# A change to a kernel

A Trainium2 kernel in raw Bass. Each change is traced through the code before it is run; then its result is given, and at the end why.

## The inputs

From the reference program:

~~~python
kernel_name = 'mk_vit_tower_d1_tok_img1024_r4_81ce07'
~~~

The reference program's inputs, by name, type and shape:

~~~text
x: float32 [8, 64, 64, 64]
L0_tok_w1: float32 [256, 1024]
L0_tok_b1: float32 [1024]
L0_tok_w2: float32 [1024, 256]
L0_tok_b2: float32 [256]
L0_tok_gamma: float32 [256]
L0_tok_beta: float32 [256]
L0_attn_in_proj_w: float32 [1288, 256]
L0_attn_conv_w: float32 [768, 1, 4]
L0_attn_conv_b: float32 [768]
L0_attn_norm_w: float32 [512]
L0_attn_out_proj_w: float32 [256, 512]
L0_attn_dt_bias: float32 [8]
L0_attn_A_log: float32 [8]
L0_attn_D_param: float32 [8]
L0_ffn_ln_gamma: float32 [256]
L0_ffn_ln_beta: float32 [256]
L0_ffn_fc1_q: int32 [256, 1024]
L0_ffn_fc1_scales: float32 [2, 1024]
L0_ffn_fc1_bias: float32 [1024]
L0_ffn_fc2_q: int32 [1024, 256]
L0_ffn_fc2_scales: float32 [8, 256]
L0_ffn_fc2_bias: float32 [256]
~~~

## The kernel

This version passes the check below. Parts that the changes do not touch are left out, as marked.

~~~python
from contextlib import ExitStack
import concourse.bass as bass
from concourse import mybir
ALU = mybir.AluOpType
ACT = mybir.ActivationFunctionType
F32 = mybir.dt.float32
F32R = mybir.dt.float32r
I32 = mybir.dt.int32
P = 128
EPS = 1e-5
class Count:
    def __init__(self, loop, per, extra):
# ... lines 13 to 30 left out
def at(value):
    return value.loop.register(value) if isinstance(value, Count) else value
def vit_tower(nc, x, tok_w1, tok_b1, tok_w2, tok_b2, tok_gamma, tok_beta, in_proj_w, conv_w, conv_b,
              norm_w, out_proj_w, dt_bias, A_log, D_param, ln_gamma, ln_beta, fc1_q, fc1_scales,
              fc1_bias, fc2_q, fc2_scales, fc2_bias, out):
    B, CIN, HH, WW = x.shape
    HR, WR = HH // 2, WW // 2
    L = HR * WR
    HID = tok_w1.shape[1]
    DM = tok_w2.shape[1]
    NH = dt_bias.shape[0]
    DI = out_proj_w.shape[1]
    HD = DI // NH
    NS = (conv_w.shape[0] - DI) // 2
    TAPS = conv_w.shape[2]
    HALO = TAPS - 1
    E_ALL = in_proj_w.shape[0]
    T = 2 * P
    TILES = B * L // T
    PER_B = L // T
    ROWS = T // WR
    NT = HID // P
    KM = DM // P
    KI = DI // P
    NCV = conv_w.shape[0] // P
    RING = 4
    assert CIN * 4 == 2 * P and KM == 2 and NS == P and PER_B == 4 and fc1_q.shape[1] == HID
    ctx = ExitStack()
    with ctx:
# ... lines 60 to 64 left out
        w2 = [sb(f"w2_{p}", [P, NT, DM], F32R) for p in ("hi", "lo")]
        win = [sb(f"win_{p}", [P, KM, E_ALL], F32R) for p in ("hi", "lo")]
        wout = [sb(f"wout_{p}", [P, KI, DM], F32R) for p in ("hi", "lo")]
        f1 = [sb(f"f1_{p}", [P, KM, HID], F32R) for p in ("hi", "lo")]
        f2 = [sb(f"f2_{p}", [P, NT, DM], F32R) for p in ("hi", "lo")]
        ident = sb("ident", [P, P])
        ident4 = sb("ident4", [P, 4, P])
        zeros = sb("zeros", [P, P])
        notfirst = sb("notfirst", [P, 1])
        b1c = sb("b1c", [P, NT])
        fcb = sb("fcb", [P, NT])
        fcb_raw = sb("fcb_raw", [P, NT])
        fcb_part = sb("fcb_part", [P, NT])
        cw = sb("cw", [P, NCV, TAPS])
# ... lines 79 to 92 left out
        hfull = sb("hfull", [P, RING, T])
        ffull = sb("ffull", [P, RING, T])
        hid = [sb(f"hid_{p}", [P, NT, T], F32R) for p in ("hi", "lo")]
# ... lines 96 to 98 left out
        uT = [sb(f"uT_{p}", [P, KM, T], F32R) for p in ("hi", "lo")]
        raw = sb("raw", [P, NCV, HALO + T])
        acc = sb("acc", [P, 3, T])
# ... lines 102 to 109 left out
        dec = sb("dec", [P, 2, NH])
        decz = sb("decz", [P, 2, 2, NH])
        pT = sb("pT", [2 * NH, P])
        pp = sb("pp", [P, 2, 2, 2, NH])
# ... lines 114 to 119 left out
        S = sb("S", [P, DI])
# ... lines 121 to 127 left out
        res = sb("res", [P, 2, 2, DM])
        f = sb("f", [P, 2, DM])
        fT = [sb(f"fT_{p}", [P, KM, T], F32R) for p in ("hi", "lo")]
        ob = sb("ob", [P, 2, DM])
# ... lines 132 to 141 left out
        wide = [bank("wide0"), bank("wide1")]
        tmb = bank("tmb")
        trb = bank("trb")
        bcb = bank("bcb")
        yib = bank("yib")
        yxb = bank("yxb")
# ... lines 148 to 164 left out
        tok1_done = sem("tok1_done")
        gelu_done = sem("gelu_done")
        tok_hi = sem("tok_hi")
        tok_lo = sem("tok_lo")
        tok2_done = sem("tok2_done")
        y_stats = sem("y_stats")
# ... lines 171 to 174 left out
        uT_done = sem("uT_done")
        uT_hi = sem("uT_hi")
        uT_lo = sem("uT_lo")
        xbc_done = sem("xbc_done")
        halo_ready = sem("halo_ready")
        raw_done = sem("raw_done")
        tap0_done = sem("tap0_done")
        taps = sem("taps")
        xc_done = sem("xc_done")
        z_done = sem("z_done")
        sz_done = sem("sz_done")
        dt_done = sem("dt_done")
        dt_act = sem("dt_act")
        dt_vec = sem("dt_vec")
        decT_done = sem("decT_done")
        pT_done = sem("pT_done")
        ppT_done = sem("ppT_done")
        pp_done = sem("pp_done")
# ... lines 193 to 196 left out
        xtm_done = sem("xtm_done")
# ... lines 198 to 201 left out
        xdt_done = sem("xdt_done")
        xd_done = sem("xd_done")
        xw_done = sem("xw_done")
        yinter_done = sem("yinter_done")
        yintra_done = sem("yintra_done")
        ds_done = sem("ds_done")
        s_decayed = sem("s_decayed")
        s_done = sem("s_done")
        ya_done = sem("ya_done")
# ... lines 211 to 221 left out
        yT_lo = sem("yT_lo")
        outp_done = sem("outp_done")
        h2_stats = sem("h2_stats")
        x3_stats = sem("x3_stats")
        x3_done = sem("x3_done")
        f_done = sem("f_done")
        res_steps = sem("res_steps")
        fT_done = sem("fT_done")
        fT_hi = sem("fT_hi")
        fT_lo = sem("fT_lo")
        fc1_done = sem("fc1_done")
        silu_done = sem("silu_done")
        fc_hi = sem("fc_hi")
        fc_lo = sem("fc_lo")
        fc2_done = sem("fc2_done")
        out_ready = sem("out_ready")
        out_stored = [sem("out_stored0"), sem("out_stored1")]
        def wait(eng, s, value):
            if not (isinstance(value, int) and value <= 0):
                eng.wait_ge(s, at(value))
        def passed(eng):
            eng.sem_inc(waits_passed, 1)
# ... lines 244 to 255 left out
        def known(k, test):
            return test(k) if isinstance(k, int) else True
        def has_next(k):
            return known(k, lambda i: i + 1 < TILES)
        def has_scan(k):
            return known(k, lambda i: 0 <= i < TILES)
        def has_prev(k):
            return known(k, lambda i: i >= 1)
# ... lines 264 to 407 left out
        def _(pool):
# ... lines 409 to 421 left out
            def scale_x(k, q, c):
                g, par = 2 * k + c, q % 2
                pool.wait_ge(xtm_done, at(g + 1))
# ... lines 425 to 435 stand in the diff
                                   ALU.mult).then_inc(xw_done, 1)
# ... lines 437 to 442 stand in the diff
            def gate(k, c):
                g = 2 * k + c
                pool.wait_ge(yb_done, at(g + 1))
                pool.wait_ge(xd_done, at(g + 1))
                pool.tensor_tensor(yb[:, c, :], yb[:, c, :], xtm[:, :], ALU.add).then_inc(y_steps, 1)
# ... lines 448 to 450 left out
            def inverse_rms(k, c):
                g = 2 * k + c
                pool.wait_ge(msq_done, at(g + 1))
                pool.tensor_tensor(yr[:, c:c + 1], msq[:, c:c + 1], mhalf[:, :], ALU.pow).then_inc(yr_done, 1)
# ... lines 455 to 461 left out
            def std_h2(k, c):
                g = 2 * k + c
                inverse_std(2, c, h2_stats, 5 * g + 5, pow_h2, 2 * g)
            def std_x3(k, c):
                g = 2 * k + c
                inverse_std(3, c, x3_stats, 4 * g + 4, pow_x3, 2 * g)
# ... lines 468 to 470 left out
            def std_h1(j, c):
                g = 2 * j + c
                inverse_std(1, c, h1_stats, 4 * g + 4, pow_h1, 2 * g)
# ... lines 474 to 480 left out
            def affine(j, q, c):
                g, par = 2 * j + c, q % 2
# ... lines 483 to 487 left out
            def halo(j, q):
                wait(pool, taps, 3 * NCV * j)
                passed(pool)
                if q % PER_B == 0:
                    pool.memset(raw[:, :, 0:HALO], 0.0).then_inc(halo_ready, 1)
                else:
                    pool.tensor_copy(raw[:, :, 0:HALO], raw[:, :, T:T + HALO]).then_inc(halo_ready, 1)
            def step(k, q):
                j, i = k + 1, k - 1
# ... lines 497 to 507 stand in the diff
                    gate(k, 0)
                if has_next(k):
# ... lines 510 to 531 stand in the diff
        @block.scalar
        def _(act):
            act.wait_ge(const_loaded, at(16 * len(CONSTS)))
            act.activation(expa[:, :, :], alog[:, :, :], ACT.Exp).then_inc(expa_ready, 1)
            for n, (kind, i) in enumerate(LOADS):
                for p, (hi, lo) in enumerate(parts(kind, i)):
# ... lines 538 to 546 left out
            def split_x(j, q):
                act.wait_ge(x_loaded[q % 2], at(32 * count_pairs(j, q)))
                wait(act, tok1_done, NT * j)
                act.activation(xs[0][:, :, :], xin[q % 2][:, :].rearrange("p (t b) -> p b t", b=2),
                               ACT.Copy).then_inc(xs_hi, 1)
            def x_and_b(k, c):
                g = 2 * k + c
                act.wait_ge(xT_done, at(g + 1))
                wait(act, y_steps, 2 * g - 1)
                act.activation(xtm[:, :], trb[:, :], ACT.Copy).then_inc(xtm_done, 1)
                act.wait_ge(bT_done, at(g + 1))
                wait(act, ds_done, g)
                act.activation(btm[:, :], yib[:, 0:NS], ACT.Copy).then_inc(btm_done, 1)
            def y_turned(k, c):
                g = 2 * k + c
                act.wait_ge(yT_done, at(g + 1))
                wait(act, outp_done, g)
                act.activation(yT[0][:, :, :], trb[:, :].rearrange("p (k t) -> p k t", t=P),
                               ACT.Copy).then_inc(yT_hi, 1)
# ... lines 566 to 568 left out
            def norm_x3(k, c):
                g = 2 * k + c
                act.wait_ge(pow_h2, at(2 * g + 2))
                wait(act, res_steps, 2 * g - 3)
                normalise(x3[:, c, :], h2[:, c, :], 2, c).then_inc(x3_done, 1)
            def norm_f(k, c):
                g = 2 * k + c
                act.wait_ge(pow_x3, at(2 * g + 2))
                wait(act, fT_done, k)
                normalise(f[:, c, :], x3[:, c, :], 3, c).then_inc(f_done, 1)
            def norm_y(j, c):
                g = 2 * j + c
                act.wait_ge(pow_y, at(2 * g + 2))
                normalise(ytok[:, c, :], ytok[:, c, :], 0, c).then_inc(norm1_done, 1)
            def norm_u(j, q, c):
                g = 2 * j + c
                act.wait_ge(pow_h1, at(2 * g + 2))
                wait(act, uT_done, j)
                normalise(u[:, c, :], h1[:, q % 2, c, :], 1, c).then_inc(u_done, 1)
            def square(k, c):
                g = 2 * k + c
                act.wait_ge(y_steps, at(2 * g + 2))
# ... lines 591 to 597 stand in the diff
                        wait(act, lo_done, NT * i + n + 1 - RING)
# ... lines 599 to 647 stand in the diff
                if has_next(k):
                    act.wait_ge(uT_done, at(j + 1))
# ... lines 650 to 655 stand in the diff
                        act.wait_ge(xbc_done, at(m + 1))
                        act.activation(raw[:, n, HALO:HALO + T], wide[n % 2][:, 0:T], ACT.Copy).then_inc(raw_done, 1)
                        wait(act, xc_done, m - 2)
                        act.activation(acc[:, n % 3, :], wide[n % 2][:, 0:T], ACT.Identity,
# ... lines 660 to 675 stand in the diff
                    act.wait_ge(dt_act, at(4 * j + 1))
                    act.activation(dex[:, :, :], dab[:, :, :], ACT.Exp, scale=-1.0).then_inc(dt_act, 1)
# ... lines 678 to 686 stand in the diff
                    wait(act, xT_done, 2 * j)
                    wait(act, bT_done, 2 * j)
                    wait(act, yinter_done, 2 * j)
                act.activation(xc[:, n, :], acc[:, n % 3, :], ACT.Silu).then_inc(xc_done, 1)
# ... lines 691 to 695 left out
        def _(pe):
            def product(dst, pairs):
                n = len(pairs)
                for m, (lhs, rhs) in enumerate(pairs):
                    pe.matmul(dst, lhs[0], rhs[0], start=(m == 0), stop=False)
                    pe.matmul(dst, lhs[0], rhs[1], start=False, stop=False)
                    last = pe.matmul(dst, lhs[1], rhs[0], start=False, stop=(m == n - 1))
                return last
            pe.wait_ge(ident_ready, 9)
            for n, (kind, i) in enumerate(LOADS):
# ... lines 706 to 725 left out
                elif kind == "f1":
                    pe.wait_ge(dequant, at(IN_FC.index(n) + 1))
                    for t in range(NT):
                        last = pe.matmul(tmb[:, i * NT + t:i * NT + t + 1], stage[n % 2][:, t * P:(t + 1) * P],
                                         lnb[:, i:i + 1], start=True, stop=True)
                    last.then_inc(beta_product, 1)
            def prepare(k, q, c):
                g, par, t = 2 * k + c, q % 2, slice(c * P, (c + 1) * P)
# ... lines 734 to 741 left out
                for n in range(KI):
                    last = pe.transpose(trb[:, n * P:(n + 1) * P], xc[:, n, t], ident[:, :])
                last.then_inc(xT_done, 1)
                wait(pe, yb_done, g)
                pe.transpose(yib[:, 0:NS], xc[:, KI, t], ident[:, :]).then_inc(bT_done, 1)
# ... lines 747 to 753 stand in the diff
                wait(pe, scan_done, 2 * g + half)
                for h in range(4):
                    col = decz[:, par, c, half * 4 + h:half * 4 + h + 1]
                    last = pe.transpose(bcb[:, h * P:(h + 1) * P], col.to_broadcast([P, P]), ident[:, :])
                last.then_inc(bcast_done, 1)
# ... lines 759 to 765 stand in the diff
                for h in range(NH):
                    if h % 4 == 0:
                        pe.wait_ge(mask_done, at(2 * g + h // 4 + 1))
                    last = pe.matmul(yib[:, h * HD:(h + 1) * HD], dmat[:, h, :], xdt[:, h * HD:(h + 1) * HD],
# ... lines 770 to 773 left out
            def turn_y(k, c):
                g = 2 * k + c
                pe.wait_ge(y_steps, at(2 * g + 2))
                for n in range(KI):
                    last = pe.transpose(trb[:, n * P:(n + 1) * P], yb[:, c, n * P:(n + 1) * P], ident[:, :])
                last.then_inc(yT_done, 1)
            def out_proj(k, c):
                g = 2 * k + c
# ... lines 782 to 791 stand in the diff
                    if has_next(k):
                        if n >= 2:
                            pe.wait_ge(gelu_done, at(NT * j + n - 1))
                        else:
# ... lines 796 to 841 stand in the diff
                        if n >= 2:
                            pe.wait_ge(silu_done, at(NT * i + n - 1))
                        elif has_next(k):
                            pe.wait_ge(gelu_done, at(NT * j + NT + n - 1))
                        elif has_scan(k):
                            pe.wait_ge(sz_done, 2 * k + n + 1)
                        else:
# ... lines 849 to 922 stand in the diff
        @block.vector
        def _(dve):
            dve.wait_ge(const_loaded, at(16 * len(CONSTS)))
            dve.tensor_scalar(fb2[:, :], fb2[:, :], 0.5, None, ALU.mult).then_inc(const_ready, 1)
# ... lines 927 to 942 left out
            def split_x(j, q):
                dve.wait_ge(xs_hi, at(j + 1))
                dve.tensor_tensor(xs[1][:, :, :], xin[q % 2][:, :].rearrange("p (t b) -> p b t", b=2),
                                  xs[0][:, :, :], ALU.subtract).then_inc(xs_lo, 1)
# ... lines 947 to 959 left out
            def mask(k, c, half):
# ... lines 961 to 965 left out
                dve.tensor_tensor(dmat[:, hs, :], dmat[:, hs, :], dsb[:, 0:P].unsqueeze(1).to_broadcast([P, 4, P]),
                                  ALU.mult).then_inc(mask_done, 1)
            def y_lo(k, c):
                dve.wait_ge(yT_hi, at(2 * k + c + 1))
                dve.tensor_tensor(yT[1][:, :, :], trb[:, :].rearrange("p (k t) -> p k t", t=P), yT[0][:, :, :],
                                  ALU.subtract).then_inc(yT_lo, 1)
# ... lines 972 to 977 stand in the diff
                                  ALU.mult).then_inc(ya_done, 1)
                dve.wait_ge(ya_done, at(g + 1))
                dve.wait_ge(yintra_done, at(g + 1))
                dve.tensor_tensor(yb[:, c, :], yb[:, c, :], yib[:, :], ALU.add).then_inc(yb_done, 1)
            def state(k, q, c):
# ... lines 983 to 1010 left out
            def stats_x3(k, c):
                g = 2 * k + c
                dve.wait_ge(x3_done, at(g + 1))
                moments(x3[:, c, :], 3, c, x3_stats, 4 * g)
            def stats_y(j, c):
# ... lines 1016 to 1019 left out
                dve.wait_ge(y_stats, at(5 * g + 1))
                moments(ytok[:, c, :], 0, c, y_stats, 5 * g + 1)
            def stats_h1(j, q, c):
                g, par = 2 * j + c, q % 2
                dve.wait_ge(h1_steps, at(2 * g + 2))
# ... lines 1025 to 1041 stand in the diff
                if has_next(k):
# ... lines 1043 to 1114 stand in the diff
                                         op0=ALU.max, op1=ALU.add).then_inc(dt_vec, 1)
                dve.wait_ge(dt_vec, at(4 * j + 2))
                dve.tensor_tensor(da[:, :, :], dtt[:, par, :, :], expa[:, :, :], ALU.mult).then_inc(dt_vec, 1)
# ... lines 1118 to 1131 stand in the diff
        'L0_attn_in_proj_w', 'L0_attn_conv_w', 'L0_attn_conv_b', 'L0_attn_norm_w', 'L0_attn_out_proj_w',
        'L0_attn_dt_bias', 'L0_attn_A_log', 'L0_attn_D_param', 'L0_ffn_ln_gamma', 'L0_ffn_ln_beta',
# ... lines 1134 to 1154 left out
~~~

## The check

Each version is built for the chip and then run in the instruction-level simulator with its race detector on. The run must end, and the outputs must be finite and agree with the reference within bounds. A version can fail by a data race, a semaphore race, a deadlock, NaN or inf, wrong values, a read of memory that it has not written, or a refusal by the build. The simulator fills memory that was never written with NaN and refuses most reads of bytes that still belong to an earlier tile.

## Change 1, to the kernel above

~~~diff
--- before.py
+++ after.py
@@ -425,11 +425,14 @@
                 wait(pool, yintra_done, g)
                 pool.tensor_tensor(heads(xdt[:, :]), heads(xtm[:, :]), per_head(dtt[:, par, c, :]),
                                    ALU.mult).then_inc(xdt_done, 1)
+            def skip_x(k, c):
+                g = 2 * k + c
                 pool.wait_ge(xdt_done, at(g + 1))
                 pool.tensor_tensor(heads(xtm[:, :]), heads(xtm[:, :]), per_head(dpar[:, :]),
                                    ALU.mult).then_inc(xd_done, 1)
             def decay_x(k, c):
                 g = 2 * k + c
+                pool.wait_ge(xdt_done, at(g + 1))
                 pool.wait_ge(dlast_done, at(2 * g + 2))
                 wait(pool, ds_done, g)
                 pool.tensor_tensor(heads(xw[:, :]), heads(xdt[:, :]), per_head(dlast[:, :]),
@@ -437,6 +440,7 @@
             def decay_state(k, q, c):
                 g, par = 2 * k + c, q % 2
                 pool.wait_ge(yinter_done, at(g + 1))
+                pool.wait_ge(pp_done, at(k + 1))
                 wait(pool, s_done, g)
                 pool.tensor_tensor(heads(S[:, :]), heads(S[:, :]), per_head(pp[:, par, 1, c, :]),
                                    ALU.mult).then_inc(s_decayed, 1)
@@ -497,11 +501,11 @@
                 if has_scan(k):
                     scale_x(k, q, 0)
                 if has_prev(k):
-                    std_h2(i, 1)
+                    std_x3(i, 1)
                 if has_scan(k):
                     decay_x(k, 0)
+                    skip_x(k, 0)
                 if has_prev(k):
-                    std_x3(i, 1)
                     residual(i, q - 1, 1)
                 if has_scan(k):
                     decay_state(k, q, 0)
@@ -510,22 +514,28 @@
                     halo(j, q + 1)
                     std_y(j, 0)
                     affine(j, q + 1, 0)
+                if has_scan(k):
+                    inverse_rms(k, 0)
+                if has_next(k):
                     std_y(j, 1)
+                if has_scan(k):
+                    scale_x(k, q, 1)
+                if has_next(k):
+                    std_h1(j, 0)
                     affine(j, q + 1, 1)
                 if has_scan(k):
-                    inverse_rms(k, 0)
-                    scale_x(k, q, 1)
                     std_h2(k, 0)
                 if has_next(k):
-                    std_h1(j, 0)
                     std_h1(j, 1)
                 if has_scan(k):
                     decay_x(k, 1)
+                    skip_x(k, 1)
                     std_x3(k, 0)
                     decay_state(k, q, 1)
                     gate(k, 1)
                     residual(k, q, 0)
                     inverse_rms(k, 1)
+                    std_h2(k, 1)
             pool.wait_ge(const_ready, at(1))
             pool.wait_ge(dequant, at(len(IN_FC)))
             steps(pool, step)
@@ -591,7 +601,7 @@
                 wait(act, sq_done, g)
                 wait(act, msq_done, g - 1)
                 act.activation(sq[:, :], yb[:, c, :], ACT.Square, accum_out=ssum[:, c:c + 1]).then_inc(sq_done, 1)
-            def hidden(i, func, bias, done, full, full_done, hi_done, lo_done, between):
+            def hidden(i, func, bias, done, full, full_done, hi_done, lo_done, hid_free, between):
                 for n in range(NT + 1):
                     if n < NT:
                         act.wait_ge(done, at(NT * i + n + 1))
@@ -599,49 +609,48 @@
                         act.activation(full[:, n % RING, :], wide[n % 2][:, 0:T], func,
                                        bias=bias[:, n:n + 1]).then_inc(full_done, 1)
                     if n >= 1:
+                        if n == 1:
+                            wait(act, *hid_free)
                         act.wait_ge(full_done, at(NT * i + n))
                         act.activation(hid[0][:, n - 1, :], full[:, (n - 1) % RING, :], ACT.Copy).then_inc(hi_done, 1)
                     between(n)
             def step(k, q):
                 j, i = k + 1, k - 1
                 def in_tok1(n):
-                    if has_prev(k) and n == 2:
-                        norm_x3(i, 1)
-                    if has_prev(k) and n == 6:
+                    if has_scan(k) and n == 1:
+                        x_and_b(k, 0)
+                    if has_prev(k) and n == 4:
                         norm_f(i, 1)
                 def in_fc1(n):
-                    if has_scan(k) and n == 1:
+                    if has_next(k) and n in (0, 4):
+                        norm_u(j, q + 1, n // 4)
+                    if has_scan(k) and n == 3:
                         norm_x3(k, 0)
-                    if has_next(k) and n in (3, 4):
-                        norm_u(j, q + 1, n - 3)
-                    if has_scan(k) and n == 6:
-                        norm_f(k, 0)
-                if has_scan(k):
-                    x_and_b(k, 0)
-                if has_next(k):
-                    wait(act, fc2_done, 2 * (j - 2))
-                    hidden(j, ACT.Gelu, b1c, tok1_done, hfull, gelu_done, tok_hi, tok_lo, in_tok1)
+                if has_next(k):
+                    hidden(j, ACT.Gelu, b1c, tok1_done, hfull, gelu_done, tok_hi, tok_lo,
+                           (fc2_done, 2 * (j - 2)), in_tok1)
                 else:
                     for n in range(NT):
                         in_tok1(n)
                 if has_scan(k):
                     square(k, 0)
-                if has_next(k):
-                    norm_y(j, 0)
-                    norm_y(j, 1)
-                if has_scan(k):
                     y_turned(k, 0)
-                    x_and_b(k, 1)
                 if has_prev(k):
                     act.wait_ge(fT_done, at(i + 1))
                     wait(act, fc1_done, NT * i)
-                    act.activation(fT[0][:, :, :], trb[:, :].rearrange("p (k t) -> p k t", t=T),
+                    act.activation(fT[0][:, :, :], yxb[:, :].rearrange("p (k t) -> p k t", t=T),
                                    ACT.Copy).then_inc(fT_hi, 1)
-                    if has_next(k):
-                        act.wait_ge(tok2_done, at(2 * j + 2))
-                    else:
-                        act.wait_ge(fc2_done, 2 * i)
-                    hidden(i, ACT.Silu, fcb, fc1_done, ffull, silu_done, fc_hi, fc_lo, in_fc1)
+                if has_next(k):
+                    norm_y(j, 0)
+                if has_scan(k):
+                    x_and_b(k, 1)
+                if has_next(k):
+                    norm_y(j, 1)
+                if known(k, lambda i: i + 2 < TILES):
+                    split_x(k + 2, q + 2)
+                if has_prev(k):
+                    hidden(i, ACT.Silu, fcb, fc1_done, ffull, silu_done, fc_hi, fc_lo,
+                           (tok2_done, 2 * j + 2) if has_next(k) else (fc2_done, 2 * i), in_fc1)
                 else:
                     for n in range(NT):
                         in_fc1(n)
@@ -650,6 +659,11 @@
                     wait(act, dt_done, j)
                     act.activation(uT[0][:, :, :], trb[:, :].rearrange("p (k t) -> p k t", t=T),
                                    ACT.Copy).then_inc(uT_hi, 1)
+                if has_scan(k):
+                    square(k, 1)
+                    norm_f(k, 0)
+                    y_turned(k, 1)
+                if has_next(k):
                     act.wait_ge(halo_ready, at(j + 1))
                     for n in range(NCV):
                         m = NCV * j + n
@@ -660,16 +674,15 @@
                                        scale=cw[:, n, HALO:TAPS], bias=cb[:, n:n + 1]).then_inc(tap0_done, 1)
                         if n >= 2:
                             conv_silu(k, j, n - 2)
-                    for n in range(NCV - 2, NCV):
-                        conv_silu(k, j, n)
                     for c in range(2):
                         act.wait_ge(z_done, at(2 * j + c + 1))
                         wait(act, y_steps, 4 * j - 2 + 2 * c)
                         act.activation(sz[:, c, :], wide[c][:, :], ACT.Silu).then_inc(sz_done, 1)
                 if has_scan(k):
-                    square(k, 1)
-                    y_turned(k, 1)
-                if has_next(k):
+                    norm_x3(k, 1)
+                if has_next(k):
+                    for n in range(NCV - 2, NCV):
+                        conv_silu(k, j, n)
                     act.preload_act_table_set("natural_log_exp_and_others")
                     act.wait_ge(dt_vec, at(4 * j + 1))
                     act.activation(dab[:, :, :], dtr[:, :, :], ACT.Abs).then_inc(dt_act, 1)
@@ -678,9 +691,8 @@
                     act.wait_ge(dt_act, at(4 * j + 2))
                     act.activation(dln[:, :, :], dex[:, :, :], ACT.Ln, bias=1.0).then_inc(dt_act, 1)
                     act.wait_ge(dt_vec, at(4 * j + 3))
+                    wait(act, decT_done, j)
                     act.activation(dec[:, :, :], da[:, :, :], ACT.Exp, scale=-1.0).then_inc(dt_act, 1)
-                if known(k, lambda i: i + 2 < TILES):
-                    split_x(k + 2, q + 2)
             def conv_silu(k, j, n):
                 act.wait_ge(taps, at(3 * (NCV * j + n - n % 2) + 2 * HALO - 1 + n % 2))
                 if n == 0:
@@ -747,7 +759,7 @@
                 wait(pe, s_done, g)
                 pe.matmul(dsb[:, 0:P], xc[:, KI, t], xc[:, KI + 1, t], start=True, stop=True).then_inc(bc_done, 1)
                 if c == 0:
-                    pe.wait_ge(pp_done, at(k + 1))
+                    pe.wait_ge(dt_vec, at(4 * k + 4))
                 spread(k, q, c, 0)
             def spread(k, q, c, half):
                 g, par = 2 * k + c, q % 2
@@ -759,7 +771,10 @@
             def scan_products(k, c):
                 g, t = 2 * k + c, slice(c * P, (c + 1) * P)
                 wait(pe, s_done, g)
-                wait(pe, ya_done, g)
+                if c == 1 and has_prev(k):
+                    pe.wait_ge(fT_lo, at(k))
+                else:
+                    wait(pe, ya_done, g)
                 pe.matmul(yxb[:, :], xc[:, KI + 1, t], S[:, :], start=True, stop=True).then_inc(yinter_done, 1)
                 pe.wait_ge(xdt_done, at(g + 1))
                 pe.wait_ge(btm_done, at(g + 1))
@@ -782,10 +797,52 @@
                 pe.wait_ge(yT_lo, at(g + 1))
                 product(tmb[:, 0:DM], [([w[:, n, :] for w in yT], [w[:, n, :] for w in wout])
                                        for n in range(KI)]).then_inc(outp_done, 1)
+            def turn_decays(k):
+                if known(k, lambda m: m >= 2):
+                    pe.wait_ge(out_ready, at(2 * k - 2))
+                else:
+                    pe.wait_ge(h2_stats if k == 1 else y_stats, 6)
+                pe.transpose(tmb[0:2 * NH, 0:P], dec[:, :, :].rearrange("p c h -> p (c h)"),
+                             ident[:, :]).then_inc(decT_done, 1)
+            def turn_products(k):
+                pe.wait_ge(pT_done, at(k + 1))
+                passed(pe)
+                pe.transpose(tmb[:, P:P + 2 * NH], pT[:, :], ident[0:2 * NH, 0:2 * NH])
+                pe.transpose(tmb[:, P + 2 * NH:P + 4 * NH], pT[:, P - 1:P].to_broadcast([2 * NH, P]),
+                             ident[0:2 * NH, 0:2 * NH]).then_inc(ppT_done, 1)
+            def tok2(j, c):
+                for m in range(NT):
+                    pe.wait_ge(tok_lo, at(NT * j + m + 1))
+                    last = product_part(tmb[:, 0:DM], hid, w2, m, c)
+                last.then_inc(tok2_done, 1)
+            def fc2(i, c):
+                for m in range(NT):
+                    pe.wait_ge(fc_lo, at(NT * i + m + 1))
+                    last = product_part(tmb[:, 0:DM], hid, f2, m, c)
+                last.then_inc(fc2_done, 1)
+            def product_part(dst, lhs, rhs, m, c):
+                for o, (a, b) in enumerate(((0, 0), (0, 1), (1, 0))):
+                    last = pe.matmul(dst, lhs[a][:, m, c * P:(c + 1) * P], rhs[b][:, m, :],
+                                     start=(m == 0 and o == 0), stop=(m == NT - 1 and o == 2))
+                return last
+            def turn_pair(dst, src):
+                for n in range(KM):
+                    for c in range(2):
+                        last = pe.transpose(dst[:, n * T + c * P:n * T + (c + 1) * P], src[:, c, n * P:(n + 1) * P],
+                                            ident[:, :])
+                return last
+            def channels(k, j, n):
+                if n >= 2:
+                    pe.wait_ge(tap0_done, at(NCV * j + n - 1))
+                elif has_prev(k):
+                    pe.wait_ge(silu_done, at(NT * (k - 1) + NT + n - 1))
+                else:
+                    pe.wait_ge(gelu_done, at(NT * j + NT + n - 1))
+                e = DI + n * P
+                product(wide[n % 2][:, 0:T], [([w[:, m, e:e + P] for w in win], [v[:, m, :] for v in uT])
+                                              for m in range(KM)]).then_inc(xbc_done, 1)
             def step(k, q):
                 j, i = k + 1, k - 1
-                if has_scan(k):
-                    prepare(k, q, 0)
                 if has_next(k):
                     pe.wait_ge(xs_lo, at(j + 1))
                 for n in range(NT):
@@ -796,46 +853,39 @@
                             wait(pe, sz_done, 2 * j + n - 1)
                         product(wide[n % 2][:, 0:T], [([w[:, m, n * P:(n + 1) * P] for w in w1], [v[:, m, :] for v in xs])
                                                       for m in range(KM)]).then_inc(tok1_done, 1)
-                    if has_scan(k) and n == 3:
-                        spread(k, q, 0, 1)
+                    if has_scan(k):
+                        if n == 1:
+                            prepare(k, q, 0)
+                        if n == 3:
+                            turn_decays(k)
+                        if n == 4:
+                            spread(k, q, 0, 1)
+                        if n == 5:
+                            turn_products(k)
                 if has_scan(k):
                     scan_products(k, 0)
                 if has_next(k):
-                    for c in range(2):
-                        if c == 1:
-                            pe.wait_ge(y_stats, at(10 * j + 1))
-                        elif known(k, lambda m: m >= 2):
-                            pe.wait_ge(out_ready, at(2 * i))
-                        elif has_scan(k):
-                            pe.wait_ge(h2_stats if k == 1 else y_stats, 6)
-                        for m in range(NT):
-                            pe.wait_ge(tok_lo, at(NT * j + m + 1))
-                            lhs = [v[:, m, c * P:(c + 1) * P] for v in hid]
-                            for o, (a, b) in enumerate(((0, 0), (0, 1), (1, 0))):
-                                last = pe.matmul(tmb[:, 0:DM], lhs[a], w2[b][:, m, :],
-                                                 start=(m == 0 and o == 0), stop=(m == NT - 1 and o == 2))
-                        last.then_inc(tok2_done, 1)
+                    if has_scan(k):
+                        pe.wait_ge(pp_done, at(k + 1))
+                    tok2(j, 0)
                 if has_scan(k):
                     pe.wait_ge(xtm_done, at(2 * k + 1))
                     turn_y(k, 0)
+                if has_prev(k):
+                    pe.wait_ge(ya_done, at(2 * k + 1) if has_scan(k) else 2 * TILES)
+                    pe.wait_ge(f_done, at(2 * i + 2))
+                    turn_pair(yxb, f).then_inc(fT_done, 1)
+                if has_next(k):
+                    pe.wait_ge(y_stats, at(10 * j + 1))
+                    tok2(j, 1)
+                if has_scan(k):
+                    prepare(k, q, 1)
                     if has_next(k):
                         pe.wait_ge(y_stats, at(10 * j + 6))
                     else:
-                        pe.wait_ge(out_ready, 2 * i)
+                        pe.wait_ge(pp_done, k + 1)
                     out_proj(k, 0)
-                if has_scan(k):
-                    prepare(k, q, 1)
                 if has_prev(k):
-                    if has_scan(k):
-                        pe.wait_ge(xtm_done, at(2 * k + 2))
-                    else:
-                        pe.wait_ge(yT_lo, at(2 * TILES))
-                    pe.wait_ge(f_done, at(2 * i + 2))
-                    for n in range(KM):
-                        for c in range(2):
-                            last = pe.transpose(trb[:, n * T + c * P:n * T + (c + 1) * P], f[:, c, n * P:(n + 1) * P],
-                                                ident[:, :])
-                    last.then_inc(fT_done, 1)
                     pe.wait_ge(fT_lo, at(i + 1))
                 for n in range(NT):
                     if has_prev(k):
@@ -849,74 +899,59 @@
                             pe.wait_ge(silu_done, NT * i + n - 1)
                         product(wide[n % 2][:, 0:T], [([w[:, m, n * P:(n + 1) * P] for w in f1], [v[:, m, :] for v in fT])
                                                       for m in range(KM)]).then_inc(fc1_done, 1)
-                    if has_scan(k) and n == 3:
+                    if has_scan(k) and n == 2:
                         spread(k, q, 1, 1)
                 if has_scan(k):
                     scan_products(k, 1)
                 if has_next(k):
                     pe.wait_ge(u_done, at(2 * j + 2))
+                    if has_scan(k):
+                        pe.wait_ge(xtm_done, at(2 * k + 2))
+                    turn_pair(trb, u).then_inc(uT_done, 1)
+                if has_prev(k):
+                    if has_scan(k):
+                        pe.wait_ge(h2_stats, at(10 * k + 1))
+                    else:
+                        pe.wait_ge(out_ready, 2 * i)
+                    fc2(i, 0)
+                if has_next(k):
+                    pe.wait_ge(uT_lo, at(j + 1))
+                    channels(k, j, 0)
+                if has_scan(k):
+                    if has_next(k):
+                        pe.wait_ge(uT_lo, at(j + 1))
+                    else:
+                        pe.wait_ge(xtm_done, 2 * k + 2)
+                    turn_y(k, 1)
+                if has_next(k):
+                    channels(k, j, 1)
+                    channels(k, j, 2)
+                if has_scan(k):
                     if has_prev(k):
-                        pe.wait_ge(fT_lo, at(i + 1))
-                    elif has_scan(k):
-                        pe.wait_ge(xtm_done, 2)
-                    for n in range(KM):
-                        for c in range(2):
-                            last = pe.transpose(trb[:, n * T + c * P:n * T + (c + 1) * P], u[:, c, n * P:(n + 1) * P],
-                                                ident[:, :])
-                    last.then_inc(uT_done, 1)
-                    pe.wait_ge(uT_lo, at(j + 1))
-                    for n in range(NCV):
-                        if n >= 2:
-                            pe.wait_ge(tap0_done, at(NCV * j + n - 1))
-                        elif has_prev(k):
-                            pe.wait_ge(silu_done, at(NT * i + NT + n - 1))
-                        else:
-                            pe.wait_ge(gelu_done, at(NT * j + NT + n - 1))
-                        e = DI + n * P
-                        product(wide[n % 2][:, 0:T], [([w[:, m, e:e + P] for w in win], [v[:, m, :] for v in uT])
-                                                      for m in range(KM)]).then_inc(xbc_done, 1)
-                    for c in range(2):
-                        pe.wait_ge(tap0_done, at(NCV * j + NCV + c - 1))
-                        product(wide[c][:, :], [([v[:, m, c * P:(c + 1) * P] for v in uT], [w[:, m, 0:DI] for w in win])
-                                                for m in range(KM)]).then_inc(z_done, 1)
+                        pe.wait_ge(out_ready, at(2 * i + 1))
+                    else:
+                        pe.wait_ge(h2_stats, 1)
+                    out_proj(k, 1)
+                if has_next(k):
+                    channels(k, j, 3)
                     wait(pe, scan_done, 4 * j)
                     for c in range(2):
                         last = product(bcb[:, c * NH:(c + 1) * NH],
                                        [([v[:, m, c * P:(c + 1) * P] for v in uT], [w[:, m, E_ALL - NH:E_ALL] for w in win])
                                         for m in range(KM)])
                     last.then_inc(dt_done, 1)
-                if has_scan(k):
-                    if has_next(k):
-                        pe.wait_ge(uT_lo, at(j + 1))
+                    for n in range(4, NCV):
+                        channels(k, j, n)
+                    for c in range(2):
+                        pe.wait_ge(tap0_done, at(NCV * j + NCV + c - 1))
+                        product(wide[c][:, :], [([v[:, m, c * P:(c + 1) * P] for v in uT], [w[:, m, 0:DI] for w in win])
+                                                for m in range(KM)]).then_inc(z_done, 1)
+                if has_prev(k):
+                    if has_scan(k):
+                        pe.wait_ge(h2_stats, at(10 * k + 6))
                     else:
-                        pe.wait_ge(fT_lo, i + 1)
-                    turn_y(k, 1)
-                    pe.wait_ge(h2_stats, at(10 * k + 1))
-                    out_proj(k, 1)
-                if has_prev(k):
-                    for c in range(2):
-                        if c == 1:
-                            pe.wait_ge(out_ready, at(2 * i + 1))
-                        elif has_scan(k):
-                            pe.wait_ge(h2_stats, at(10 * k + 6))
-                        else:
-                            pe.wait_ge(out_ready, 2 * i)
-                        for m in range(NT):
-                            pe.wait_ge(fc_lo, at(NT * i + m + 1))
-                            lhs = [v[:, m, c * P:(c + 1) * P] for v in hid]
-                            for o, (a, b) in enumerate(((0, 0), (0, 1), (1, 0))):
-                                last = pe.matmul(tmb[:, 0:DM], lhs[a], f2[b][:, m, :],
-                                                 start=(m == 0 and o == 0), stop=(m == NT - 1 and o == 2))
-                        last.then_inc(fc2_done, 1)
-                if has_next(k):
-                    pe.wait_ge(dt_act, at(4 * j + 4))
-                    pe.transpose(bcb[0:2 * NH, P:2 * P], dec[:, :, :].rearrange("p c h -> p (c h)"),
-                                 ident[:, :]).then_inc(decT_done, 1)
-                    pe.wait_ge(pT_done, at(j + 1))
-                    passed(pe)
-                    pe.transpose(bcb[:, 2 * P:2 * P + 2 * NH], pT[:, :], ident[0:2 * NH, 0:2 * NH])
-                    pe.transpose(bcb[:, 2 * P + 2 * NH:2 * P + 4 * NH], pT[:, P - 1:P].to_broadcast([2 * NH, P]),
-                                 ident[0:2 * NH, 0:2 * NH]).then_inc(ppT_done, 1)
+                        pe.wait_ge(out_ready, 2 * i + 1)
+                    fc2(i, 1)
             pe.wait_ge(w_lo, at(FIRST_PART[-1]))
             pe.wait_ge(fcb_ready, at(2))
             steps(pe, step)
@@ -972,6 +1007,7 @@
             def gather_y(k, q, c):
                 g, par = 2 * k + c, q % 2
                 dve.wait_ge(yinter_done, at(g + 1))
+                dve.wait_ge(pp_done, at(k + 1))
                 wait(dve, yT_done, g - 1)
                 wait(dve, sq_done, g - 1)
                 dve.tensor_tensor(heads(yb[:, c, :]), heads(yxb[:, :]), per_head(pp[:, par, 0, c, :]),
@@ -1025,17 +1061,22 @@
                 moments(h1[:, par, c, :], 1, c, h1_stats, 4 * g)
             def step(k, q):
                 j, i = k + 1, k - 1
-                if has_scan(k):
-                    scan(k, 0, 0)
-                    mask(k, 0, 0)
+                if has_prev(k):
+                    stats_x3(i, 1)
                 for n in range(NT):
                     if has_next(k):
                         hidden_lo(j, n, hfull, tok_hi, tok_lo)
-                    if has_scan(k) and n == 3:
-                        scan(k, 0, 1)
-                        mask(k, 0, 1)
-                    if has_prev(k) and n == 4:
-                        stats_x3(i, 1)
+                    if has_scan(k):
+                        if n == 0:
+                            scan(k, 0, 0)
+                            mask(k, 0, 0)
+                        if n == 3:
+                            multiply_up(k)
+                        if n == 4:
+                            scan(k, 0, 1)
+                            mask(k, 0, 1)
+                        if n == 6:
+                            keep_products(k, q)
                 if has_scan(k):
                     gather_y(k, q, 0)
                     state(k, q, 0)
@@ -1043,72 +1084,78 @@
                     stats_y(j, 0)
                 if has_scan(k):
                     mean_square(k, 0)
+                    y_lo(k, 0)
+                if has_prev(k):
+                    dve.wait_ge(fT_hi, at(i + 1))
+                    dve.tensor_tensor(fT[1][:, :, :], yxb[:, :].rearrange("p (k t) -> p k t", t=T), fT[0][:, :, :],
+                                      ALU.subtract).then_inc(fT_lo, 1)
                 if has_next(k):
                     stats_y(j, 1)
-                if has_scan(k):
-                    y_lo(k, 0)
-                    stats_h2(k, q, 0)
+                    stats_h1(j, q + 1, 0)
+                if has_scan(k):
                     scan(k, 1, 0)
                     mask(k, 1, 0)
-                if has_prev(k):
-                    dve.wait_ge(fT_hi, at(i + 1))
-                    dve.tensor_tensor(fT[1][:, :, :], trb[:, :].rearrange("p (k t) -> p k t", t=T), fT[0][:, :, :],
-                                      ALU.subtract).then_inc(fT_lo, 1)
+                    stats_h2(k, q, 0)
+                if known(k, lambda m: m + 2 < TILES):
+                    split_x(k + 2, q + 2)
                 for n in range(NT):
                     if has_prev(k):
                         hidden_lo(i, n, ffull, fc_hi, fc_lo)
-                    if has_next(k) and n in (1, 2):
-                        stats_h1(j, q + 1, n - 1)
+                    if has_next(k) and n == 2:
+                        stats_h1(j, q + 1, 1)
                     if has_scan(k) and n == 3:
                         scan(k, 1, 1)
                         mask(k, 1, 1)
-                    if has_scan(k) and n == 4:
+                    if has_scan(k) and n == 5:
                         stats_x3(k, 0)
                 if has_scan(k):
                     gather_y(k, q, 1)
-                    state(k, q, 1)
                 if has_next(k):
                     dve.wait_ge(uT_hi, at(j + 1))
                     dve.tensor_tensor(uT[1][:, :, :], trb[:, :].rearrange("p (k t) -> p k t", t=T), uT[0][:, :, :],
                                       ALU.subtract).then_inc(uT_lo, 1)
-                    convolve(j)
+                if has_scan(k):
+                    state(k, q, 1)
+                if has_prev(k):
+                    output(i, q - 1, 0)
                 if has_scan(k):
                     mean_square(k, 1)
                     y_lo(k, 1)
                 if has_next(k):
+                    convolve(j, 0)
+                if has_scan(k):
+                    stats_h2(k, q, 1)
+                if has_next(k):
+                    convolve(j, 2)
+                    step_bias(j)
+                    convolve(j, 4)
                     time_steps(j, q + 1)
-                if has_scan(k):
-                    stats_h2(k, q, 1)
                 if has_prev(k):
-                    for c in range(2):
-                        dve.wait_ge(fc2_done, at(2 * i + c + 1))
-                        dve.wait_ge(res_steps, at(4 * i + 2 * c + 2))
-                        wait(dve, out_stored[c], 16 * i)
-                        dve.tensor_tensor(ob[:, c, :], tmb[:, 0:DM], res[:, (q + 3) % 2, c, :],
-                                          ALU.add).then_inc(out_ready, 1)
-                if has_next(k):
-                    running_products(j, q + 1)
-                if known(k, lambda m: m + 2 < TILES):
-                    split_x(k + 2, q + 2)
-            def convolve(j):
-                for n in range(0, NCV, 2):
-                    for t in range(1, TAPS):
-                        for m in (n, n + 1):
-                            seq = 3 * (NCV * j + n)
-                            if t == 1:
-                                dve.wait_ge(tap0_done, at(NCV * j + m + 1))
-                                dve.wait_ge(raw_done, at(NCV * j + m + 1))
-                            else:
-                                dve.wait_ge(taps, at(seq + 2 * (t - 2) + (m - n) + 1))
-                            o = HALO - t
-                            dve.scalar_tensor_tensor(out=acc[:, m % 3, :], in0=raw[:, m, o:o + T],
-                                                     scalar=cw[:, m, HALO - t:HALO - t + 1], in1=acc[:, m % 3, :],
-                                                     op0=ALU.mult, op1=ALU.add).then_inc(taps, 1)
-            def time_steps(j, q):
-                par = q % 2
+                    output(i, q - 1, 1)
+            def output(i, q, c):
+                dve.wait_ge(fc2_done, at(2 * i + c + 1))
+                dve.wait_ge(res_steps, at(4 * i + 2 * c + 2))
+                wait(dve, out_stored[c], 16 * i)
+                dve.tensor_tensor(ob[:, c, :], tmb[:, 0:DM], res[:, q % 2, c, :], ALU.add).then_inc(out_ready, 1)
+            def convolve(j, n):
+                seq = 3 * (NCV * j + n)
+                for t in range(1, TAPS):
+                    for m in (n, n + 1):
+                        if t == 1:
+                            dve.wait_ge(tap0_done, at(NCV * j + m + 1))
+                            dve.wait_ge(raw_done, at(NCV * j + m + 1))
+                        else:
+                            dve.wait_ge(taps, at(seq + 2 * (t - 2) + (m - n) + 1))
+                        o = HALO - t
+                        dve.scalar_tensor_tensor(out=acc[:, m % 3, :], in0=raw[:, m, o:o + T],
+                                                 scalar=cw[:, m, HALO - t:HALO - t + 1], in1=acc[:, m % 3, :],
+                                                 op0=ALU.mult, op1=ALU.add).then_inc(taps, 1)
+            def step_bias(j):
                 dve.wait_ge(dt_done, at(j + 1))
                 dve.tensor_tensor(dtr[:, :, :], bcb[:, 0:2 * NH].rearrange("p (c h) -> p c h", c=2), dtb[:, :, :],
                                   ALU.add).then_inc(dt_vec, 1)
+            def time_steps(j, q):
+                par = q % 2
                 dve.wait_ge(dt_vec, at(4 * j + 1))
                 dve.wait_ge(dt_act, at(4 * j + 3))
                 dve.scalar_tensor_tensor(out=dtt[:, par, :, :], in0=dtr[:, :, :], scalar=0.0, in1=dln[:, :, :],
@@ -1118,14 +1165,14 @@
                 dve.wait_ge(dt_act, at(4 * j + 4))
                 dve.tensor_scalar(decz[:, par, :, :], dec[:, :, :], notfirst[:, 0:1], None,
                                   ALU.mult).then_inc(dt_vec, 1)
-            def running_products(j, q):
-                par = q % 2
-                dve.wait_ge(decT_done, at(j + 1))
-                dve.tensor_tensor_scan(pT[:, :], bcb[0:2 * NH, P:2 * P], zeros[0:2 * NH, :], 1.0, ALU.mult,
+            def multiply_up(k):
+                dve.wait_ge(decT_done, at(k + 1))
+                dve.tensor_tensor_scan(pT[:, :], tmb[0:2 * NH, 0:P], zeros[0:2 * NH, :], 1.0, ALU.mult,
                                        ALU.add).then_inc(pT_done, 1)
-                dve.wait_ge(ppT_done, at(j + 1))
-                dve.tensor_copy(pp[:, par, :, :, :].rearrange("p a c h -> p (a c h)"),
-                                bcb[:, 2 * P:2 * P + 4 * NH]).then_inc(pp_done, 1)
+            def keep_products(k, q):
+                dve.wait_ge(ppT_done, at(k + 1))
+                dve.tensor_copy(pp[:, q % 2, :, :, :].rearrange("p a c h -> p (a c h)"),
+                                tmb[:, P:P + 4 * NH]).then_inc(pp_done, 1)
             split_x(0, 0)
             steps(dve, step)
 _INS = ['x', 'L0_tok_w1', 'L0_tok_b1', 'L0_tok_w2', 'L0_tok_b2', 'L0_tok_gamma', 'L0_tok_beta',
~~~

### Trace

1. The hunks, in order.
 - Pool: `skip_x` is split out of `scale_x`. `decay_x` gains `xdt_done`. `decay_state` gains `pp_done`. The step order changes, and `std_h2(k, 1)` moves into step k.
 - ACT: `hidden` takes `hid_free`. `x_and_b`, `norm_f`, `norm_x3`, `norm_u`, `square`, `y_turned` and `split_x` move. fT is read from `yxb`. The write of `dec` gains `decT_done`.
 - PE: `prepare` waits `dt_vec` instead of `pp_done`. The decay transposes go from `bcb` to `tmb`, one step later. The f transposes go from `trb` to `yxb`. fc2 is split around `out_proj(k, 1)`.
 - DVE: `running_products` becomes `multiply_up` and `keep_products`. `output`, `step_bias` and `convolve(j, n)` are separated.

2. Does `tmb` keep one user at a time? Middle step, PE order:
 - `turn_decays(k)` waits `out_ready >= 2k-2`. Step k-1 ran `output(k-2, ·)`, whose last count is 2(k-2)+2 = 2k-2.
 - `turn_products` waits `pT_done`, set after the DVE read.
 - `tok2(j, 0)` waits `pp_done >= k+1`, set by the copy out.
 - `tok2(j, 1)` waits `y_stats` 10j+1.
 - `out_proj(k, 0)` waits 10j+6.
 - `fc2(i, 0)` waits `h2_stats` 10k+1.
 - `out_proj(k, 1)` waits `out_ready` 2i+1.
 - `fc2(i, 1)` waits `h2_stats` 10k+6.
 
 The ring is closed by those eight waits.

3. The ends of that ring.
 - k=0: `y_stats >= 6` is the read of `tok2(0, 1)`.
 - k=1: `h2_stats >= 6` is the read of `out_proj(0, 1)`, since step 0 has no fc2. At k=0 `out_proj(0, 1)` waits `h2_stats` 1.
 - k=TILES-1: no tok2, so `out_proj(k, 0)` waits `pp_done`.
 - k=TILES: `fc2(i, 0)` waits `out_ready` 2i and `fc2(i, 1)` waits 2i+1.
 
 Each names the previous reader.

4. Is `dec` ready at `turn_decays`, and safe from overwriting? `prepare(k, q, 0)` runs at n=1 and waits `dt_vec` 4k+4, which DVE raises only after `dt_act` 4k+4. Overwriting waits `decT_done >= j`, and `turn_decays(j-1)` brings it to j. The same `dt_vec` wait covers `decz` and the `step_bias` read of `bcb` before `spread` rewrites that bank.

5. `pp` now appears in its own step, with parity `q % 2`. Its printed readers, `gather_y` and `decay_state`, use `par = q % 2` and now wait `pp_done >= k+1`. The overwrite two tiles later follows `state(k-2, 1)` on DVE, past `s_decayed`. Nothing is left open here on the printed lines.

6. `yxb` as the f bank: KM*T = 512 fp32, exactly one 2 KiB bank, the size limit the Trainium skill's PSUM page gives. `turn_pair(yxb, f)` waits `ya_done` 2k+1, the read of the c=0 product. ACT reads, then DVE reads after `fT_hi`. `scan_products(k, 1)` waits `fT_lo >= k`, which is tile i's count. The next tile's c=0 product waits `ya_done` 2k+2. At k=TILES the wait is 2*TILES. Ordered throughout.

7. `trb`. `turn_y(k, 0)` waits `xtm_done` 2k+1. `turn_pair(trb, u)` waits `xtm_done` 2k+2. `turn_y(k, 1)` waits `uT_lo`. But `prepare(k, q, 1)` used to follow `out_proj(k, 0)` and its `yT_lo` wait; now it comes before. Can its transposes overwrite `trb` under `y_lo(k, 0)`? The PE waits printed just ahead (`ya_done`, `f_done`, `y_stats` 10j+1) do not cover `y_lo`. The start of `prepare` (lines 734 to 741) is left out and is where such a wait would stand. It stays open.

8. uT: ACT rewrites it after `wait(act, dt_done, j)`, yet the dt product now precedes channels 4, 5 and z. A race? ACT itself passed `z_done` 2(j-1)+2 in the previous step before `sz`, and PE matmuls complete in program order per the Trainium skill's TensorE page. z is the last reader, so the rewrite is ordered. DVE's half waits `uT_hi`.

9. `hid`: the wait now sits at n=1, before the first `hi` write. Gelu at n=0 writes only `full`. `fc2_done >= 2(j-2)` = 2k-2 is the fc2 of tile k-2, the latest one issued. `tok2_done >= 2j+2` covers both tok2 halves. DVE's `lo` writes follow `hi`.

10. Deadlock in the first loop.
 - DVE at n=0 waits the broadcast from `prepare`, which PE issues after tok1 n=1; `hidden_lo(0)` needs only tok1 n=1.
 - `turn_products` at n=5 stands after tok1 n=5. It waits `multiply_up`, after `hidden_lo(3)`, which needs Gelu 4 and so tok1 n=4. Satisfied.
 - `keep_products` at n=6 needs tok1 n=7 at most, which PE issues after `turn_products`.
 - ACT at n=4 waits `std_x3(i, 1)`; Pool precedes it with `scale_x`, fed by ACT at n=1. `stats_x3(i, 1)` opens the DVE step, fed by `norm_x3(i, 1)` in the step before.

11. Deadlock in the middle. ACT: `square(0)`, `y_turned(0)`, fT, `norm_y(0)`, `x_and_b(1)`, `norm_y(1)`. `norm_y(1)` needs Pool's `std_y(j, 1)`, behind `inverse_rms(k, 0)`, fed by `mean_square(k, 0)` earlier on DVE. `scale_x(k, 1)` needs `x_and_b(1)`, before `norm_y(1)`. `norm_u(j, 0)` needs `std_h1(j, 0)`, fed by `stats_h1(j, 0)` before the fc loop. ACT at n=3 needs `std_h2(k, 0)`, with `stats_h2(k, 0)` before that loop. At n=4 `norm_u(j, 1)` needs `stats_h1` after `hidden_lo(2)`, whose `hi` came at ACT n=3. No cycle.

12. Deadlock in the tail. PE channel 2 needs `tap0` of channel 0, which ACT issues after `y_turned(k, 1)`; its transposes precede channel 1. `out_proj(k, 1)` needs `output(i, 0)` and `y_lo(k, 1)`, both before `convolve(j, 0)` on DVE. `norm_x3(k, 1)` needs Pool's last `std_h2`, after `residual(k, q, 0)`; `norm_f(k, 0)` precedes it on ACT. NCV is 6 if KI is 4 (512 columns of `trb`): `convolve` at 0, 2, 4 covers every pair and `xc[:, KI + 1]` is the last.

13. Pool's split: `skip_x` scales `xtm` in place after `xdt_done`, and `gate` waits `xd_done`. `x_and_b(k, 1)` waits `y_steps` 4k+1, the add that reads `xtm`. `norm_x3(k, 1)` waits `res_steps` 4k-1, the x3 read of `residual(i, q - 1, 1)`.

14. `split_x(k + 2)` waits `tok1_done` NT*(k+2), met in this step. PE's `passed` moves from `has_next` to `has_scan`; no consumer of `waits_passed` is printed, so its count cannot be tested.

15. Weighing: the printed chain has no gap. The riskiest new access is PE's reuse of `tmb` for the decays, closed by `pe.wait_ge(out_ready, at(2 * k - 2))` and `pe.wait_ge(pp_done, at(k + 1))`. The open points are `prepare`'s unprinted waits on `trb`, a possible race, and the count of `waits_passed`. The forecast is a pass, with a data race on `trb` as the likeliest failure.

Verdict before the run: it passes the check (chance of passing: 66 in 100).

### Result

The version passed the check.

## Why change 1 passed

A near version failed with a data race:

~~~text
RaceCondition: Single-core race (core 0)
READ(pp) without proper synchronization with prior op WRITE(pp) which is DVE instruction #91, but this READ is only synchronized with DVE instructions through #87.
Prior Instruction I-11679 : DVE TensorCopy wait:S[ppT_done]>=1 out=[dt.float32@pp_set:[[64, 128], [1, 32]]] in=[dt.float32@tmb_set+128:[[512, 128], [1, 32]]]  update:S[pp_done]++1
Current Instruction I-370 :  PL TensorTensor wait:S[yinter_done]>=1 out=[dt.float32@S_set:[[512, 128], [1, 512]]] in=[dt.float32@S_set:[[512, 128], [1, 512]], dt.float32@pp_set+16:[[64, 128], [1, 8], [0, 64]]] op=AluOpType.mult  update:S[s_decayed]++1
~~~

From that version to this one:

~~~diff
--- before.py
+++ after.py
@@ -441,4 +441,5 @@
                 g, par = 2 * k + c, q % 2
                 pool.wait_ge(yinter_done, at(g + 1))
+                pool.wait_ge(pp_done, at(k + 1))
                 wait(pool, s_done, g)
                 pool.tensor_tensor(heads(S[:, :]), heads(S[:, :]), per_head(pp[:, par, 1, c, :]),
@@ -1007,4 +1008,5 @@
                 g, par = 2 * k + c, q % 2
                 dve.wait_ge(yinter_done, at(g + 1))
+                dve.wait_ge(pp_done, at(k + 1))
                 wait(dve, yT_done, g - 1)
                 wait(dve, sq_done, g - 1)
~~~

The place most likely to break is `pp`. Before the change PE waited `pp_done` (`pe.wait_ge(pp_done, at(k + 1))`) in `prepare` at c == 0, ahead of both scan products, so a reader that waited `yinter_done` was also behind the write of `pp`. The change replaces that wait with `dt_vec` and moves the copy into `keep_products`, in the same step. The product that raises `yinter_done` for c == 0 is issued before PE's new `pp_done` wait, which stands ahead of `tok2(j, 0)`. So `yinter_done` no longer implies that `pp` is written.

The near version shows the result: Pool's multiply of `S` by `pp`, waiting only `S[yinter_done]>=1`, is not ordered behind DVE's `TensorCopy` that raises `pp_done`; the read is covered through DVE #87, the write is #91. The line that closes it is `pool.wait_ge(pp_done, at(k + 1))` in `decay_state`. The matching wait in `gather_y` orders DVE's own read behind DVE's own write; its failure alone is not run.

The rule is from the message: a read must be synchronised with the prior write. That waits are needed across engines is also the Trainium skill's (the architecture page). On a chip the near version's Pool read could take old `pp`: not run.

The trace in hindsight. Step 5 decided it: `decay_state` and `gather_y` "now wait `pp_done >= k+1`". It did not say why the wait became necessary, namely that PE's wait left `prepare`; the near version shows that. Step 15 named `tmb` as the riskiest access, while the near failure lay in `pp`.

Step 7 (the start of `prepare`) and step 14 (the count of `waits_passed`) rest on lines left out. The pass settles the doubts of steps 7 and 14 for the simulator's check; it does not show what closes them.

To carry over. When a wait on a producer's semaphore is removed from or moved later on one engine, list the readers on other engines that were ordered only through that engine's later semaphore, and check that each now waits on the producer itself or on a later semaphore that is still behind the producer.
